# A change to a kernel

A Trainium2 kernel in raw Bass. Each change is traced through the code before it is run; then its result is given, and at the end why.

## The inputs

The reference program's inputs, by name, type and shape:

~~~text
x: float32 [4, 512, 128]
ctx_768: float32 [4, 32, 96]
mask_BxS2_bf1: bool [4, 32]
g_xattn: float32 [2]
g_ffn: float32 [2]
L0_xattn_Wq: float32 [128, 512]
L0_xattn_Wk: float32 [96, 512]
L0_xattn_Wv: float32 [96, 512]
L0_xattn_Wout: float32 [512, 128]
L0_xattn_bout: float32 [128]
L0_ffn_Wg: float32 [128, 8]
L0_ffn_w1: float32 [128, 512]
L0_ffn_w2: float32 [512, 128]
L1_xattn_Wq: float32 [128, 128]
L1_xattn_Wk: float32 [96, 128]
L1_xattn_Wv: float32 [96, 128]
L1_xattn_Wo: float32 [128, 128]
L1_ffn_Wg: float32 [8, 128]
L1_ffn_routing_bias: float32 [8]
L1_ffn_W1: float32 [8, 341, 128]
L1_ffn_W2: float32 [8, 341, 128]
L1_ffn_W3: float32 [8, 128, 341]
L1_ffn_Ws1: float32 [341, 128]
L1_ffn_Ws2: float32 [341, 128]
L1_ffn_Ws3: float32 [128, 341]
~~~

## The kernel

This version passes the check below. Parts that the changes do not touch are left out, as marked.

~~~python
import concourse.bass as bass
from concourse import mybir
from contextlib import ExitStack
ROWS, D = 128, 128
UNITS, TILES = 4, 16
PER_UNIT = TILES // UNITS
UTOK = ROWS * PER_UNIT
KEYS, CTX = 32, 96
HEADS = (8, 16)
HEAD_DIM = (64, 8)
DFF0 = 512
CH0 = DFF0 // ROWS
# ... lines 13 to 35 left out
def flamingo_kernel(nc, x, ctx_wk0, wv0, wq0t, wo0, wkv1, square_w, small, bout, mask, ff0, ew,
# ... lines 37 to 40 left out
    with ctx:
        def sb(name, shape, dt=f32):
            return ctx.enter_context(nc.sbuf_tensor(name, shape, dt))
        def sem(name):
            return ctx.enter_context(nc.semaphore(name))
# ... lines 46 to 51 left out
        GH = [sb(f"g{i}_hi", [ROWS, UNITS, HEADS[i] * KEYS], f32r) for i in range(2)]
        GL = [sb(f"g{i}_lo", [ROWS, UNITS, HEADS[i] * KEYS], f32r) for i in range(2)]
# ... lines 54 to 63 left out
        SC = [arena[:, UTOK * i:UTOK * (i + 1)] for i in range(6)]
        PTS = arena[:, 6 * UTOK:14 * UTOK].rearrange("p (i c n) -> p i c n", i=2, c=4)
        wv0_sb = SC[2]
        ctx_wk0_sb = arena[:, 3 * UTOK:5 * UTOK]
        ctx_sb, wk0_sb = ctx_wk0_sb[0:CTX, 0:ROWS], ctx_wk0_sb[0:CTX, ROWS:ROWS + DFF0]
        wq0_sb, wo0_sb, kT0, vT0 = (arena[:, n * UTOK:(n + 1) * UTOK].rearrange("p (h n) -> p h n", h=4)
# ... lines 70 to 78 left out
        free0 = [t for v in (GH[0][:].bitcast(f32), GL[0][:].bitcast(f32))
# ... lines 80 to 120 left out
        BANK = [ctx.enter_context(nc.psum_tensor(f"bank{i}", [ROWS, 512], f32)) for i in range(8)]
        XT, AUX, OT, OB = BANK[0], BANK[1], BANK[6], BANK[7]
# ... lines 123 to 129 left out
        in_k0, in_wq0, in_wo0, in_wv0 = sem("in_k0"), sem("in_wq0"), sem("in_wo0"), sem("in_wv0")
# ... lines 131 to 138 left out
        k0_ps, v0_ps, k0_sb, v0_sb = sem("k0_ps"), sem("v0_ps"), sem("k0_sb"), sem("v0_sb")
        kv1_ps, kv1_done, kvb_done = sem("kv1_ps"), sem("kv1_done"), sem("kvb_done")
        g_ps = [sem(f"g{i}_ps") for i in range(2)]
        g_hi = [sem(f"g{i}_hi_done") for i in range(2)]
        g_lo = [sem(f"g{i}_lo_done") for i in range(2)]
# ... lines 144 to 160 left out
        x_new = [sem(f"x_new{s}") for s in range(4)]
# ... lines 162 to 167 left out
        wb_in = [sem(f"wb_in{i}") for i in range(EXPERTS + 2)]
        h_ps, v_ps, silu_done, act_done = sem("h_ps"), sem("v_ps"), sem("silu_done"), sem("act_done")
        act_hi, act_lo = sem("act_hi_done"), sem("act_lo_done")
        tail_silu, tail_gated, tail_act = sem("tail_silu"), sem("tail_gated"), sem("tail_act")
        tail_hi, tail_lo, tail_sum, tail_back = sem("tail_hi"), sem("tail_lo"), sem("tail_sum"), sem("tail_back")
        silu_gated, sum_sb, last_slot = sem("silu_gated"), sem("sum_sb"), sem("last_slot_free")
        stored = sem("stored")
        def xt(u):
            return slice(u * UTOK, (u + 1) * UTOK)
        def heads_of(view, n):
            return view.rearrange("p (h j) -> p h j", h=n)
        LAG_EXP, LAG_SUM, LAG_NORM, LAG_PT, LAG_AV, LAG_RES = 1, 1, 2, 3, 4, 5
        PER_STEP = (2, 1)
# ... lines 181 to 199 stand in the diff
            return AUX if (i, u) == (0, 2) else BANK[6 + u % 2]
        def unit_ends(i, t):
            return 0 <= t < STEPS[i] and t % UNIT_STEPS[i] == UNIT_STEPS[i] - 1
        AHEAD, SUM_AT, BACK_AT, RES_AT, EDGE = 3, 2, 1, 4, 5
        HUP, VUP, WORK = (BANK[2], BANK[4]), (BANK[3], BANK[5], BANK[7], AUX), XT
        HALF = UTOK // 2
        HALVES = (slice(0, HALF), slice(HALF, UTOK))
        LAST = UNITS - 1, NG - 1
        def is_last(u, j):
            return isinstance(u, int) and (u, j) == LAST
        TAIL_V, TAIL_BACK = (AUX, XT), (BANK[2], BANK[4])
        def hbank(j):
            return HUP[j % 2]
# ... lines 213 to 225 left out
        def _(sp):
# ... lines 227 to 229 left out
            sp.dma_start(wv0_sb[0:CTX, :], wv0).then_inc(in_wv0, 16)
# ... lines 231 to 238 left out
            for n in range(1, 1 + LOADS):
# ... lines 240 to 242 left out
                elif RAW_OF[n] == 2:
                    sp.wait_ge(o_ps[0], STEPS[0])
                sp.dma_start(raw[RAW_OF[n]][:, 0:PER_LOAD * CCOLS], ew[n - 1]).then_inc(in_ew[n], 16)
            def gate_weights(u):
                sp.wait_ge(wT_sb, u + 1)
                rows = slice(u * EXPERTS, (u + 1) * EXPERTS)
                sp.dma_start(gate_scratch[rows, :], wT).then_inc(w_out, 16)
                sp.wait_ge(w_out, (u + 1) * 16)
                for n in range(EXPERTS + 2):
# ... lines 252 to 254 left out
                    elif n == 5:
# ... lines 256 to 263 left out
            for u in range(UNITS + 1):
                if u < UNITS:
                    gate_weights(u)
                if 1 <= u < UNITS:
                    sp.wait_ge(x_new[3], u)
                    sp.dma_start(out[u - 1], X[:, (u - 1) * PER_UNIT:u * PER_UNIT, :]).then_inc(stored, 16)
            sp.wait_ge(x_new[3], UNITS)
# ... lines 271 to 273 left out
        def _(pool):
# ... lines 275 to 285 left out
            def inverse_std(q):
                pool.wait_ge(ln_var, q + 1)
                nc.gpsimd.tensor_tensor(rs[:, q, :], ve[:, q % 2, :], mhalf[:], ALU.pow).then_inc(ln_inv, 1)
            def split_low_0(part):
                w = slice(*PLAIN0[part])
                if part == 0:
                    pool.wait_ge(raw_rounded, 1)
                last = nc.gpsimd.tensor_tensor(ff0l[:, w], raw[0][:, w], ff0h[:, w].bitcast(f32), ALU.subtract)
                if part == 3:
                    last.then_inc(raw_split, 1)
            def split_low(n):
                pool.wait_ge(raw_rounded, n + 1)
                c = slice((n - 1) * PER_LOAD, n * PER_LOAD)
                nc.gpsimd.tensor_tensor(ewl[:, c, :],
                                        raw[RAW_OF[n]][:, 0:PER_LOAD * CCOLS].rearrange("p (c n) -> p c n", c=PER_LOAD),
                                        ewh[:, c, :].bitcast(f32), ALU.subtract).then_inc(raw_split, 1)
            def attention(i):
                for s in range(STEPS[i] + LAG_NORM):
                    t = s - LAG_NORM
                    if t >= 0:
                        pool.wait_ge(p_rec[i], t + 1)
                        v = heads_of(SC[t % 6], LANES)
                        nc.gpsimd.tensor_tensor(v, v, srec[:, t % 6, :, None].to_broadcast([ROWS, LANES, KEYS]),
                                                ALU.mult).then_inc(p_norm[i], 1)
                    if s < STEPS[i]:
                        pool.wait_ge(s_max[i], s + 1)
                        v = heads_of(SC[s % 6], LANES)
                        nc.gpsimd.tensor_tensor(v, v, smax[:, s % 6, :, None].to_broadcast([ROWS, LANES, KEYS]),
# ... lines 314 to 321 stand in the diff
                    kv1[:, n, None, u * KEYS:(u + 1) * KEYS].to_broadcast([D, HEADS[1], KEYS]),
                    hm_sb[:, :, None].to_broadcast([D, HEADS[1], KEYS]), ALU.mult).then_inc(kvb_done, 1)
# ... lines 324 to 330 stand in the diff
            inverse_std(UNITS)
            for u in range(2):
                spread(KB, 0, u)
                spread(VB, 1, u)
            split_low(1)
            inverse_std(UNITS + 1)
            split_low(2)
            spread(KB, 0, 2)
            spread(VB, 1, 2)
            inverse_std(UNITS + 2)
            split_low(3)
            inverse_std(UNITS + 3)
            split_low(4)
            spread(KB, 0, 3)
            spread(VB, 1, 3)
            inverse_std(UNITS + 4)
            split_low(5)
            split_low(6)
            inverse_std(UNITS + 5)
# ... lines 350 to 355 left out
            def experts(u, j0, j1):
                for j in range(j0, j1):
                    c, r = j % NG, j % 3
                    if is_last(u, j):
                        pool.wait_ge(wb_in[WB_LAST], UNITS * 16)
                        rows = EXPERTS * ENDS
                        for n, cols in enumerate(HALVES):
# ... lines 363 to 365 left out
                    elif c >= FIRST_GATED:
# ... lines 367 to 372 left out
                    elif j == E_RSTD and not isinstance(u, int):
# ... lines 374 to 380 left out
        def _(act_e):
            act_e.dma_start(wq0_sb, wq0t).then_inc(in_wq0, 16)
            act_e.dma_start(X[:, 0:PER_UNIT, :], x[0]).then_inc(in_x[0], 16)
            def round_high(n):
                act_e.wait_ge(in_ew[n], 16)
                if n == 0:
                    nc.scalar.activation(ff0h[:, W20:WG0], raw[0][:, W20:WG0], ACT.Copy)
                    nc.scalar.activation(ff0h[:, WG1:], raw[0][:, WG1:FF0COLS], ACT.Copy).then_inc(raw_rounded, 1)
                else:
                    nc.scalar.activation(ewh[:, (n - 1) * PER_LOAD:n * PER_LOAD, :],
                                         raw[RAW_OF[n]][:, 0:PER_LOAD * CCOLS].rearrange("p (c n) -> p c n", c=PER_LOAD),
                                         ACT.Copy).then_inc(raw_rounded, 1)
            def normalise(tiles):
                act_e.wait_ge(ln_rstd, 1)
                for k in tiles:
# ... lines 396 to 405 left out
            def centred_high(part):
                act_e.wait_ge(w1_ps, part + 1)
                w = slice(0, DFF0) if part == 0 else slice(WG0, WG0 + EXPERTS)
                nc.scalar.activation(ff0h[:, w], AUX[:, 0:DFF0 if part == 0 else EXPERTS], ACT.Copy).then_inc(w1_hi, 1)
            def transposed_high(q):
                act_e.wait_ge(xt_ps, q + 1)
                nc.scalar.activation(xth[:, xt(q % UNITS)], XT[:], ACT.Copy).then_inc(xt_hi, 1)
            def gate_weights_out(n):
# ... lines 414 to 417 left out
                nc.scalar.activation(wT, bank[0:EXPERTS, :], ACT.Copy).then_inc(wT_sb, 1)
# ... lines 419 to 424 left out
            def gate_logits_out(n):
                act_e.wait_ge(glT_ps, n + 1)
                bank = AUX if isinstance(n, int) else WORK
                nc.scalar.activation(glT, bank[0:EXPERTS, :], ACT.Copy).then_inc(glT_sb, 1)
# ... lines 429 to 438 left out
            def early_scores_out(s):
                act_e.wait_ge(s_ps[1], s + 1)
                nc.scalar.activation(SC[s], score_bank(1, s)[:], ACT.Copy).then_inc(s_sb[1], 1)
            def attention(i):
                for s in range(STEPS[i] + LAG_PT):
                    if s < STEPS[i] and (i == 0 or s >= EARLY):
                        u = s // UNIT_STEPS[i]
                        if i == 0 and s % UNIT_STEPS[i] == 0:
                            act_e.wait_ge(ln_inv, u + 1)
                        act_e.wait_ge(s_ps[i], s + 1)
                        if s >= 6:
                            act_e.wait_ge(pt_ps[i], s - 5)
                        if i == 0:
                            w = HEADS[0] * KEYS
                            for n in range(PER_STEP[0]):
                                k = s * PER_STEP[0] % PER_UNIT + n
                                last = nc.scalar.activation(SC[s % 6][:, n * w:(n + 1) * w],
                                                            BANK[2 + s % 2][:, n * w:(n + 1) * w], ACT.Identity,
                                                            scale=rs[:, u, k:k + 1])
# ... lines 458 to 463 stand in the diff
                        gate_logits_out(0)
                    t = s - LAG_EXP
                    if 0 <= t < STEPS[i] and (i, t) != (1, 0):
                        exponential(i, t)
                    if i == 1 and s == STEPS[1] + LAG_PT - 1:
                        silu_of(0, 0)
                    t = s - LAG_PT
                    if t >= 0:
                        act_e.wait_ge(pt_ps[i], t + 1)
                        if i == 1 and t == 0:
                            act_e.wait_ge(raw_split, 1 + LOADS)
                        if t >= 8:
                            act_e.wait_ge(o_ps[2 * i], t - 7)
                        nc.scalar.activation(PT[t % 8], BANK[4 + t % 2][:].rearrange("p (c n) -> p c n", c=4),
                                             ACT.Copy).then_inc(pt_sb[i], 1)
                    if i == 1 and s in (LN_AT, LN_AT + 1):
                        normalise((0, 1) if s == LN_AT else (2, 3))
                    if i == 0:
                        if s in XT_AT[0]:
                            transposed_high(XT_AT[0][s])
# ... lines 484 to 499 left out
                    if i == 1 and s == VW_AT + 2:
                        ffn_tail(UNITS - 1, 2)
# ... lines 502 to 506 left out
            def vw0_out(half):
                act_e.wait_ge(vw_ps[0], half + 1)
                nc.scalar.activation(VW[0][:, 4 * half:4 * half + 4, :],
                                     (AUX, BANK[5])[half][:].rearrange("p (c n) -> p c n", c=4),
                                     ACT.Copy).then_inc(vw_sb[0], 1)
            def ffn_tail(u, part):
                if part == 0:
                    act_e.wait_ge(g_ps[1], u + 1)
                    nc.scalar.activation(GH[1][:, u, :], BANK[5][:], ACT.Copy).then_inc(g_hi[1], 1)
                if part == 2:
                    act_e.wait_ge(vw_ps[1], u + 1)
                    bank = AUX if u == UNITS - 1 else BANK[5]
                    nc.scalar.activation(VW[1][:, 4 * u:4 * u + 4, :], bank[:].rearrange("p (c n) -> p c n", c=4),
                                         ACT.Copy).then_inc(vw_sb[1], 1)
                if part == 1:
                    act_e.wait_ge(o_ps[1], u + 1)
                    if u >= 1:
                        act_e.wait_ge(b_ps[1], u)
                    nc.scalar.activation(oT[:], OT[:], ACT.Copy).then_inc(o1_sb, 1)
            act_e.wait_ge(k0_ps, 1)
            nc.scalar.activation(kT0, BANK[2][:].rearrange("p (h n) -> p h n", h=4), ACT.Identity,
# ... lines 528 to 537 stand in the diff
            attention(0)
            for g in range(2, UNITS * CH0):
                u, c = divmod(g, CH0)
                relu_high(g)
                if c < 3 and u:
# ... lines 543 to 549 stand in the diff
            ffn_tail(UNITS - 1, 0)
            early_scores_out(0)
            transposed_high(2 * UNITS + 1)
            early_scores_out(1)
            exponential(1, 0)
            ffn_tail(UNITS - 1, 1)
            attention(1)
            gate_weights_out(0)
            def high(u, j):
                act_e.wait_ge(act_done, u * NG + (j + 1))
                nc.scalar.activation(acth[:, j % 3, :], vbank(j)[:], ACT.Copy).then_inc(act_hi, 1)
            def sum_out(u):
                act_e.wait_ge(o_ps[3], u + 1)
                nc.scalar.activation(acc, OT[:], ACT.Copy).then_inc(sum_sb, 1)
# ... lines 564 to 568 left out
            def last_high():
                act_e.wait_ge(last_slot, 1)
                for n, cols in enumerate(HALVES):
                    act_e.wait_ge(tail_act, n + 1)
                    nc.scalar.activation(acth[:, LAST[1] % 3, cols], TAIL_V[n][:, cols], ACT.Copy).then_inc(tail_hi, 1)
            def last_sum():
                act_e.wait_ge(o_ps[3], UNITS)
                for cols in HALVES:
                    nc.scalar.activation(acc[:, cols], OT[:, cols], ACT.Copy).then_inc(tail_sum, 1)
            def experts(u, j0, j1):
                for j in range(j0, j1):
                    if is_last(u, j):
                        last_silu()
                    elif j >= 1:
# ... lines 583 to 587 left out
                    if not isinstance(u, int):
# ... lines 589 to 596 left out
                        if j == P_HI:
                            act_e.wait_ge(xt_ps, u + (3 * UNITS + 2))
                            nc.scalar.activation(xth[:, bass.ds((u + 1) * UTOK, UTOK)], XT[:], ACT.Copy
# ... lines 600 to 612 left out
            act_e.wait_ge(x_new[3], UNITS + 1)
            act_e.dma_start(out[UNITS - 1][:, 2:4, :], X[:, TILES - 2:TILES, :]).then_inc(stored, 16)
        @block.vector
        def _(dve):
# ... lines 617 to 621 left out
            def norm_stats(q):
                s, u = divmod(q, UNITS)
                if s == 0:
                    dve.wait_ge(in_x[u], 16)
                else:
                    dve.wait_ge(x_new[s - 1], u + 1)
                if q >= 2:
                    dve.wait_ge(ln_inv, q - 1)
                for k in range(PER_UNIT):
                    last = nc.vector.bn_stats(stats[:, k, :], X[:, u * PER_UNIT + k, :])
                last.then_inc(ln_step, 1)
            def norm_aggregate(q):
                dve.wait_ge(ln_step, 2 * q + 1)
                for k in range(PER_UNIT):
                    last = nc.vector.bn_aggr(mv[:, q % 2, k, 0:2], stats[:, k, :])
                last.then_inc(ln_step, 1)
            def norm_variance(q):
                dve.wait_ge(ln_step, 2 * q + 2)
                nc.vector.reduce_sum(ve[:, q % 2, :], mv[:, q % 2, :, 1:3], AX.X).then_inc(ln_var, 1)
# ... lines 641 to 650 left out
            def centre_wq1():
                dve.wait_ge(in_square, 16)
                nc.vector.reduce_sum(wsum1[:, 0:1], wq1_sb, AX.X).then_inc(w_step, 1)
                dve.wait_ge(w_step, 2)
                nc.vector.tensor_scalar(wsum1[:, 1:2], wsum1[:, 0:1], 1.0 / D, None, ALU.mult).then_inc(w_step, 1)
                dve.wait_ge(w_step, 3)
                nc.vector.tensor_scalar(wq1c[:], wq1_sb, wsum1[:, 1:2], float(HEAD_DIM[1]) ** -0.5, ALU.subtract,
                                        ALU.mult).then_inc(wq1_c, 1)
            def centred_low(part):
                dve.wait_ge(w1_hi, part + 1)
                w = slice(0, DFF0) if part == 0 else slice(WG0, WG0 + EXPERTS)
                nc.vector.tensor_tensor(ff0l[:, w], AUX[:, 0:DFF0 if part == 0 else EXPERTS], ff0h[:, w].bitcast(f32),
                                        ALU.subtract).then_inc(w1_lo, 1)
            def spread(col, n=EXPERTS):
                return col.to_broadcast([ROWS, PER_UNIT, n])
            def top_two(u, part):
                if part == 0:
# ... lines 668 to 674 left out
                    link(last)
                    link(nc.vector.tensor_copy(g4[:, 0, :], fs[:, :, 0]))
                    nc.vector.tensor_tensor(gq[:], fs, spread(g4[:, 0, :, None]), ALU.subtract).then_inc(gate_sub, 1)
                if part == 1:
                    dve.wait_ge(gate_exped, u + 1)
                    nc.vector.reduce_sum(f4[:, 1, :], ge[:, :, 0:2], AX.X)
                    link(nc.vector.reduce_sum(f4[:, 0, :], ge[:], AX.X))
                    link(nc.vector.reciprocal(g4[:, 2, :], f4[:, 0, :]))
                if part == 2:
                    link(nc.vector.tensor_tensor(f4[:, 2, :], f4[:, 1, :], g4[:, 2, :], ALU.mult))
                    link(nc.vector.tensor_scalar(f4[:, 3, :], f4[:, 2, :], F32_EPS, None, ALU.max))
                if part == 3:
                    link(nc.vector.reciprocal(g4[:, 5, :], f4[:, 3, :]))
# ... lines 688 to 700 stand in the diff
                    nc.vector.tensor_tensor(GL[1][:, u, :], BANK[5][:], GH[1][:, u, :].bitcast(f32),
                                            ALU.subtract).then_inc(g_lo[1], 1)
                if c == 2:
                    weighted_residual(u)
            def transposed_low(q):
                dve.wait_ge(xt_hi, q + 1)
                nc.vector.tensor_tensor(xtl[:, xt(q % UNITS)], XT[:], xth[:, xt(q % UNITS)].bitcast(f32),
                                        ALU.subtract).then_inc(xt_lo, 1)
            def largest(i, s):
                dve.wait_ge(s_sb[i], s + 1)
                if i == 1 and s < 6:
                    dve.wait_ge(p_norm[0], STEPS[0])
                nc.vector.reduce_max(smax[:, s % 6, :], heads_of(SC[s % 6], LANES), AX.X).then_inc(s_max[i], 1)
            def attention(i):
# ... lines 715 to 720 stand in the diff
                        norm_scale()
                    t = s - LAG_SUM
                    if 0 <= t < STEPS[i]:
                        dve.wait_ge(p_exp[i], t + 1)
                        nc.vector.reduce_sum(ssum[:, t % 6, :], heads_of(SC[t % 6], LANES), AX.X).then_inc(p_sum[i], 1)
                    if s in AGGR_AT[i]:
                        norm_variance(AGGR_AT[i][s])
                    if 0 <= t < STEPS[i]:
                        dve.wait_ge(p_sum[i], t + 1)
                        nc.vector.reciprocal(srec[:, t % 6, :], ssum[:, t % 6, :]).then_inc(p_rec[i], 1)
                    if s - 2 * i in XT_AT[i]:
# ... lines 732 to 739 stand in the diff
                    t = s - LAG_RES
                    if unit_ends(i, t):
                        residual(2 * i, t // UNIT_STEPS[i])
                    if s in STATS_AT[i]:
                        norm_stats(STATS_AT[i][s])
                    if i == 0:
                        if s == DRAIN:
                            relu_low(0)
                        if s == DRAIN + 1:
                            relu_low(1)
                            transposed_low(UNITS + 1)
                        if s == DRAIN + 2:
                            norm(UNITS)
                        if s == DRAIN + 3:
                            relu_low(2)
                    if i == 1:
                        for part in TAIL_GATES.get(s, ()):
                            top_four(0, part)
            def top_four(n, part):
# ... lines 759 to 761 left out
                if part == 0:
# ... lines 763 to 765 left out
                if part == 1:
# ... lines 767 to 769 left out
                if part == 2:
                    linked(nc.vector.tensor_tensor(gq[:], lg, spread(gs[:, :, 0:1]), ALU.subtract), 3)
                    nc.vector.tensor_tensor(lt, lg, spread(gs[:, :, 3:4]), ALU.is_gt).then_inc(top_sub, 1)
                    dve.wait_ge(top_sub, n + 1)
                if part == 3:
                    linked(nc.vector.tensor_tensor(lp, lg, spread(gs[:, :, 3:4]), ALU.is_equal), 4)
                    linked(nc.vector.reduce_sum(l4[:, 0, :], lt, AX.X), 5)
                if part == 4:
# ... lines 778 to 781 left out
                if part == 5:
                    linked(nc.vector.scalar_tensor_tensor(gr[:], gr[:], 4.0, lp, ALU.is_le, ALU.mult), 8)
                    linked(nc.vector.tensor_tensor(lt, lt, gr[:], ALU.add), 9)
                if part == 6:
# ... lines 786 to 790 left out
                if part == 7:
                    linked(nc.vector.tensor_tensor(lp, ge[:], lt, ALU.mult), 13)
                    linked(nc.vector.reduce_sum(l4[:, 1, :], lp, AX.X), 14)
                if part == 8:
# ... lines 795 to 799 left out
            def relu_low(g):
                dve.wait_ge(h0_hi, g + 1)
                nc.vector.scalar_tensor_tensor(actl[:, g % 3, :], HBANK[g % 3][:], 0.0,
                                               acth[:, g % 3, :].bitcast(f32), ALU.max,
                                               ALU.subtract).then_inc(h0_lo, 1)
            def norm(q):
                norm_stats(q)
                norm_aggregate(q)
                norm_variance(q)
            def residual(s, u):
                xu = X[:, u * PER_UNIT:(u + 1) * PER_UNIT, :]
                dve.wait_ge(o_ps[s], (u + 1) * UNIT_STEPS[s // 2])
                dve.wait_ge(tanh_done, 1)
                nc.vector.scalar_tensor_tensor(xu, obank(s // 2, u)[:].rearrange("p (k d) -> p k d", k=PER_UNIT),
                                               tg[:, s // 2:s // 2 + 1], xu, ALU.mult, ALU.add).then_inc(x_new[s], 1)
            def activation(u, j):
                dve.wait_ge(v_ps, u * NG + (j + 1))
                if j % NG < FIRST_GATED:
                    dve.wait_ge(silu_done, u * NG + (j + 1))
                else:
                    dve.wait_ge(silu_gated, u * GATED + (j // NG * GATED + j % NG - FIRST_GATED + 1))
                nc.vector.tensor_tensor(vbank(j)[:], silu[:, j % 3, :], vbank(j)[:], ALU.mult).then_inc(act_done, 1)
# ... lines 822 to 840 stand in the diff
            dve.wait_ge(in_small, 48)
            dve.wait_ge(consts, 8)
            nc.vector.tensor_scalar(mask_b[0:1, :], mask_i[:], 1.0, -LOWEST_BF16, ALU.subtract,
                                    ALU.mult).then_inc(mask_done, 1)
            top_two(0, 1)
            norm_stats(UNITS + 1)
            top_two(0, 2)
            top_two(0, 3)
            norm_aggregate(UNITS + 1)
            norm_variance(UNITS + 1)
# ... lines 851 to 860 stand in the diff
            ffn_tail(0, 2)
            relu_low(CH0 + 3)
            top_two(1, 2)
# ... lines 864 to 875 stand in the diff
                    if c == 1:
                        transposed_low(UNITS + u + 1)
                        top_two(u, 0)
                    if c == 2:
                        top_two(u, 1)
                        ffn_tail(u - 1, 2)
                    if c == 3:
                        if u == UNITS - 1:
                            ffn_tail(u, 0)
                            largest(1, 0)
                            transposed_low(2 * UNITS + 1)
                            largest(1, 1)
                        top_two(u, 2)
                        top_two(u, 3)
                    if c == CH0 - 1 and u < UNITS - 1:
                        norm_stats(UNITS + u + 3)
# ... lines 892 to 904 left out
            def prepare(n, j):
# ... lines 906 to 909 left out
                if j == P_LO:
                    dve.wait_ge(xt_hi, n + (3 * UNITS + 1))
                    xs = bass.ds(n * UTOK, UTOK)
                    nc.vector.tensor_tensor(xtl[:, xs], XT[:], xth[:, xs].bitcast(f32), ALU.subtract).then_inc(xt_lo, 1)
                for part, at in enumerate(GATE_STEPS):
                    if j == at:
                        top_four(n, part)
            def expert_residual(u):
                dve.wait_ge(b_ps[3], u + 1)
                xu = X[:, bass.ds(u * PER_UNIT, PER_UNIT), :]
                nc.vector.scalar_tensor_tensor(xu, WORK[:].rearrange("p (k d) -> p k d", k=PER_UNIT), tg[:, 3:4], xu,
                                               ALU.mult, ALU.add).then_inc(x_new[3], 1)
            def experts(u, j0, j1):
                for j in range(j0, j1):
# ... lines 924 to 927 left out
                    elif j >= 1:
# ... lines 929 to 945 left out
            def last_low(n):
                cols = HALVES[n]
                dve.wait_ge(tail_hi, n + 1)
                nc.vector.tensor_tensor(actl[:, LAST[1] % 3, cols], TAIL_V[n][:, cols],
                                        acth[:, LAST[1] % 3, cols].bitcast(f32), ALU.subtract).then_inc(tail_lo, 1)
            def last_residual(n):
                dve.wait_ge(tail_back, n + 1)
                xs = X[:, TILES - 4 + 2 * n:TILES - 2 + 2 * n, :]
                nc.vector.scalar_tensor_tensor(xs, TAIL_BACK[n][:, 0:HALF].rearrange("p (k d) -> p k d", k=2), tg[:, 3:4],
                                               xs, ALU.mult, ALU.add).then_inc(x_new[3], 1)
            def low(u, j):
                dve.wait_ge(act_hi, u * NG + (j + 1))
                nc.vector.tensor_tensor(actl[:, j % 3, :], vbank(j)[:], acth[:, j % 3, :].bitcast(f32),
                                        ALU.subtract).then_inc(act_lo, 1)
            experts(0, 0, 2)
            dve.wait_ge(x_new[2], UNITS)
# ... lines 962 to 974 left out
        def _(pe):
# ... lines 976 to 980 left out
            def transpose_x(q):
                s, u = divmod(q, UNITS)
                if s == 0:
                    pe.wait_ge(in_x[u], 16)
                elif q < LNS:
                    pe.wait_ge(x_new[s - 1], u + 1)
                else:
                    pe.wait_ge(xn_done, 1)
                if q >= 1:
                    pe.wait_ge(xt_lo, q)
                for k in range(PER_UNIT):
                    last = nc.tensor.transpose(XT[:, k * ROWS:(k + 1) * ROWS],
                                               X[:, u * PER_UNIT + k, :] if q < LNS else xn[:, k, :], ident)
                last.then_inc(xt_ps, 1)
            def transpose_back(u):
                pe.wait_ge(o1_sb, u + 1)
                if u >= 1:
                    pe.wait_ge(x_new[1], u)
                else:
                    pe.wait_ge(x_new[0], UNITS)
                for k in range(PER_UNIT):
                    last = nc.tensor.transpose(OB[:, k * ROWS:(k + 1) * ROWS], oT[:, k * ROWS:(k + 1) * ROWS],
                                               ident)
                last.then_inc(b_ps[1], 1)
            def scores(i, s):
                cols = HEADS[i] * KEYS
                u = s // UNIT_STEPS[i]
                if s % UNIT_STEPS[i] == 0:
# ... lines 1009 to 1014 stand in the diff
                    t = s * PER_STEP[i] + n
                    tok = slice(t * ROWS, (t + 1) * ROWS)
                    bank = score_bank(i, s)[:, n * cols:(n + 1) * cols]
                    nc.tensor.matmul(bank, xth[:, tok], GH[i][:, u, :], start=True, stop=False)
                    nc.tensor.matmul(bank, xth[:, tok], GL[i][:, u, :], start=False, stop=False)
                    last = nc.tensor.matmul(bank, xtl[:, tok], GH[i][:, u, :], start=False, stop=(i == 0))
                if i == 1:
                    last = nc.tensor.matmul(
                        bank, first_row[:],
                        mask_b[:, u * KEYS:(u + 1) * KEYS].rearrange("p (h j) -> p h j", h=1).to_broadcast([ROWS, HEADS[1], KEYS]),
                        start=False, stop=True)
                last.then_inc(s_ps[i], 1)
            def attention(i, begin_next):
                nch = HEADS[i] // 4
                for s in range(STEPS[i] + LAG_AV):
# ... lines 1030 to 1034 left out
                    elif t in (0, 1):
                        pe.wait_ge(vw_sb[1], UNITS - 1)
                        pe.wait_ge(g_lo[1], UNITS)
                    if 0 <= t < STEPS[i]:
# ... lines 1039 to 1041 left out
                        for c in range(4):
                            last = nc.tensor.transpose(BANK[4 + t % 2][:, c * ROWS:(c + 1) * ROWS],
# ... lines 1044 to 1046 left out
                    if 0 <= t < STEPS[i]:
# ... lines 1048 to 1051 left out
                        elif at == 0 and u >= 2:
                            pe.wait_ge(x_new[2 * i], u - 1)
                        elif t == 0 and i == 1:
                            pe.wait_ge(o1_sb, UNITS)
                        elif i == 1 and (at, u) == (0, 1):
                            pe.wait_ge(x_new[1], UNITS)
# ... lines 1058 to 1067 left out
                    if s in XT_AT[i]:
                        transpose_x(XT_AT[i][s])
            def make_kv0(w, bank, done):
                for h in range(4):
                    last = nc.tensor.matmul(bank[:, h * ROWS:(h + 1) * ROWS], w[0:CTX, h * ROWS:(h + 1) * ROWS],
                                            ctx_sb, start=True, stop=True)
                last.then_inc(done, 1)
            pe.wait_ge(in_k0, 16)
            make_kv0(wk0_sb, BANK[2], k0_ps)
            pe.wait_ge(in_square, 16)
            transpose_x(0)
            pe.wait_ge(wq0_c, 1)
            pe.wait_ge(k0_sb, 1)
            for h in range(HEADS[0]):
                rows = slice(h % 2 * 64, h % 2 * 64 + 64)
                last = nc.tensor.matmul(BANK[6 + h % 2][:, (h // 2) * ROWS:(h // 2 + 1) * ROWS],
                                        wq0_sb[rows, h // 2, :], kT0[rows, h // 2, :], start=True, stop=True)
            last.then_inc(g_ps[0], 1)
            pe.wait_ge(in_kv1, 16)
            for n in range(2):
# ... lines 1088 to 1095 stand in the diff
                pe.wait_ge(consts, 4)
                pe.wait_ge(v0_sb, 1)
                for u in (2 * half, 2 * half + 1):
                    for h in range(HEADS[0]):
                        n, k = u % 2 * 2 + h // 4, h % 4
                        rows = slice(h % 2 * 64, h % 2 * 64 + 64)
                        bank = (AUX, BANK[5])[u // 2]
                        o = bank[k * KEYS:(k + 1) * KEYS, n * ROWS:(n + 1) * ROWS]
                        if h == 0:
                            nc.tensor.matmul(o, ones_f[:, 0:KEYS], bo_sb[:], start=True, stop=False)
                        last = nc.tensor.matmul(o, vT0[rows, h // 2, u * KEYS:(u + 1) * KEYS], wo0_sb[rows, h // 2, :],
                                                start=(h > 0), stop=True)
                last.then_inc(vw_ps[0], 1)
            def up0(g):
# ... lines 1110 to 1119 left out
                w = slice(c * ROWS, (c + 1) * ROWS)
                product(HBANK[g % 3][:], (ff0h[:, w], ff0l[:, w]), (xth[:, xt(u)], xtl[:, xt(u)])).then_inc(h0_ps, 1)
            def down0(g):
                u, c = divmod(g, CH0)
                pe.wait_ge(h0_lo, g + 1)
                if c == 0:
                    if u >= 1:
                        pe.wait_ge(o1_sb, u)
                    else:
                        pe.wait_ge(x_new[0], 1)
                        pe.wait_ge(raw_split, 1)
                w = slice(W20 + c * D, W20 + (c + 1) * D)
# ... lines 1132 to 1134 left out
            def gate_logits(u):
                if u >= 1:
                    pe.wait_ge(gate_step, u * TOP_STEPS)
                else:
                    pe.wait_ge(x_new[0], 3)
                w = slice(WG0, WG0 + EXPERTS)
                for k in range(PER_UNIT):
                    tok = slice(u * UTOK + k * ROWS, u * UTOK + (k + 1) * ROWS)
# ... lines 1143 to 1145 left out
            def make_g1(u):
# ... lines 1147 to 1151 left out
                nc.tensor.matmul(BANK[5][:], wq1c[:], KB[:, u, :], start=True, stop=True).then_inc(g_ps[1], 1)
            def make_vw1(u):
                pe.wait_ge(kvb_done, 2 * u + 2)
                if u < UNITS - 1:
                    pe.wait_ge(g_lo[1], u + 1)
                else:
                    pe.wait_ge(gate_step, UNITS * TOP_STEPS)
                bank = BANK[5] if u < UNITS - 1 else AUX
                for c in range(4):
                    last = nc.tensor.matmul(bank[:, c * ROWS:(c + 1) * ROWS], VB[:, u, c * ROWS:(c + 1) * ROWS],
                                            wo1_sb, start=True, stop=True)
                last.then_inc(vw_ps[1], 1)
            def centre_w1(part):
                if part == 0:
                    pe.wait_ge(in_ew[0], 16)
                    pe.wait_ge(cmat_done, 1)
                    pe.wait_ge(vw_sb[0], 1)
                else:
                    pe.wait_ge(w1_lo, 1)
                w = slice(0, DFF0) if part == 0 else slice(WG0, WG0 + EXPERTS)
# ... lines 1172 to 1179 stand in the diff
                    centre_w1((s - C_AT) // 2)
                if DRAIN <= s < DRAIN + 3:
                    up0(s - DRAIN)
                if s == DRAIN + 1:
                    transpose_x(UNITS + 1)
                if s == DRAIN + 2:
                    down0(0)
                    up0(3)
                if s == DRAIN + 3:
                    gate_logits(0)
            pe.wait_ge(g_lo[0], 2)
            pe.wait_ge(consts, 4)
            attention(0, begin_ffn)
            for g in range(1, UNITS * CH0):
# ... lines 1194 to 1212 left out
            def last_up():
# ... lines 1214 to 1216 left out
                w = slice(ROWS, 2 * ROWS)
                for n, cols in enumerate(HALVES):
                    xs = slice(first + cols.start, first + cols.stop)
                    if n == 1:
                        pe.wait_ge(x_new[3], UNITS - 1)
                    product(TAIL_V[n][:, cols], (ewh[:, c, w], ewl[:, c, w]), (xth[:, xs], xtl[:, xs])).then_inc(v_ps, 1)
            def last_down():
                c, r, w = LAST[1], LAST[1] % 3, slice(2 * ROWS, 3 * ROWS)
                for n, cols in enumerate(HALVES):
# ... lines 1226 to 1228 left out
                for n, cols in enumerate(HALVES):
# ... lines 1230 to 1232 left out
            def last_back():
                pe.wait_ge(tail_silu, 2)
                for n in range(2):
                    pe.wait_ge(tail_sum, n + 1)
                    for k in range(2):
                        cols = slice(n * HALF + k * ROWS, n * HALF + (k + 1) * ROWS)
                        last = nc.tensor.transpose(TAIL_BACK[n][:, k * ROWS:(k + 1) * ROWS], acc[:, cols], ident)
                    last.then_inc(tail_back, 1)
            def up(u, j):
# ... lines 1242 to 1252 left out
                if isinstance(u, int) and u == 0 and j == 2:
                    pe.wait_ge(x_new[2], UNITS)
# ... lines 1255 to 1261 left out
                for k, (bank, done) in enumerate(((hbank(j), h_ps), (vbank(j), v_ps))):
                    w = slice(k * ROWS, (k + 1) * ROWS)
                    product(bank[:], (ewh[:, c, w], ewl[:, c, w]), xs).then_inc(done, 1)
            def down(u, j):
# ... lines 1266 to 1274 left out
                elif c == 0:
                    pe.wait_ge(x_new[2], UNITS)
                w = slice(2 * ROWS, 3 * ROWS)
# ... lines 1278 to 1282 left out
                elif isinstance(u, int) and u == UNITS - 1 and j == NG - 4:
# ... lines 1284 to 1299 left out
            def gate_logits_t(n, bank):
                w = slice(WG1, FF0COLS)
# ... lines 1302 to 1401 left out
~~~

## The check

Each version is built for the chip and then run in the instruction-level simulator with its race detector on. The run must end, and the outputs must be finite and agree with the reference within bounds. A version can fail by a data race, a semaphore race, a deadlock, NaN or inf, wrong values, a read of memory that it has not written, or a refusal by the build. The simulator fills memory that was never written with NaN and refuses most reads of bytes that still belong to an earlier tile.

## Change 1, to the kernel above

~~~diff
--- before.py
+++ after.py
@@ -181,19 +181,19 @@
         STEPS = tuple(TILES // n for n in PER_STEP)
         UNIT_STEPS = tuple(PER_UNIT // n for n in PER_STEP)
         LANES = 4 * ROWS // KEYS
-        STATS_AT = ({0: 2, 2: 3}, {2: 2 * UNITS + 2, 4: 2 * UNITS + 3, 8: 2 * UNITS + 4})
-        AGGR_AT = ({0: 1, 1: 2, 3: 3}, {3: 2 * UNITS + 2, 5: 2 * UNITS + 3, 9: 2 * UNITS + 4})
-        XT_AT = ({0: 1, 2: 2, 4: 3, 7: 4}, {1: 2 * UNITS + 2, 5: 2 * UNITS + 3, 12: 2 * UNITS + 4})
+        STATS_AT = ({1: 2, 3: 3}, {5: 2 * UNITS + 2, 6: 2 * UNITS + 3, 8: 2 * UNITS + 4})
+        AGGR_AT = ({2: 2, 4: 3}, {6: 2 * UNITS + 2, 7: 2 * UNITS + 3, 9: 2 * UNITS + 4})
+        XT_AT = ({2: 2, 4: 3, 7: 4}, {2: 2 * UNITS + 2, 6: 2 * UNITS + 3, 12: 2 * UNITS + 4})
         TAIL_GLT, TAIL_GLT_SB, TAIL_GL, TAIL_EXP, TAIL_WT = 15, 16, 16, 17, 18
         TAIL_GATES = {17: (0, 1, 2), 18: (3, 4, 5, 6, 7, 8)}
         LN_AT, C_AT = 10, 3
         TOP_STEPS = 9
+        G0_PARTS = slice(0, 1), slice(1, UNITS)
         HBANK = BANK[2:5]
         VW_AT = 2
         EARLY = 2
         def score_bank(i, s):
             return BANK[4] if (i, s) == (1, 1) else BANK[2 + (s + i) % 2]
-        SPLIT_AT = {4: 0, 5: 1, 6: 2, 8: 3}
         ROUND_AT = {2: 2, 3: 3, 4: 4, 7: 5, 8: 6, 11: 7, 12: 8}
         DRAIN = STEPS[0]
         def obank(i, u):
@@ -314,8 +314,6 @@
                                                 ALU.subtract).then_inc(s_sub[i], 1)
                     if s in AGGR_AT[i]:
                         inverse_std(AGGR_AT[i][s])
-                    if i == 0 and s in SPLIT_AT:
-                        split_low_0(SPLIT_AT[s])
             def spread(dst, n, u):
                 nc.gpsimd.tensor_tensor(
                     heads_of(dst[:, u, :], HEADS[1]),
@@ -324,7 +322,10 @@
             pool.wait_ge(in_square, 16)
             nc.gpsimd.tensor_scalar(cmat[:], ident, 1.0 / D, None, ALU.subtract).then_inc(cmat_done, 1)
             inverse_std(0)
+            inverse_std(1)
             attention(0)
+            for part in range(4):
+                split_low_0(part)
             pool.wait_ge(kv1_done, 1)
             pool.wait_ge(in_square, 16)
             pool.wait_ge(pt_ps[0], STEPS[0] - 2)
@@ -458,6 +459,8 @@
                         else:
                             last = nc.scalar.activation(SC[s % 6], score_bank(i, s)[:], ACT.Copy)
                         last.then_inc(s_sb[i], 1)
+                        if i == 0 and s == 1:
+                            transposed_high(1)
                         if i == 1 and s - 1 in XT_AT[1]:
                             transposed_high(XT_AT[1][s - 1])
                     if i == 1 and s == TAIL_GLT_SB:
@@ -528,10 +531,12 @@
                                  scale=float(HEAD_DIM[0]) ** -0.5).then_inc(k0_sb, 1)
             transposed_high(0)
             act_e.wait_ge(g_ps[0], 1)
-            for n in range(2):
-                nc.scalar.activation(
-                    GH[0][:].rearrange("p b (h i j) -> p b h i j", h=4, i=2)[:, :, :, n, :],
-                    BANK[6 + n][:].rearrange("p (h b j) -> p b h j", h=4, b=UNITS), ACT.Copy).then_inc(g_hi[0], 1)
+            for blocks in G0_PARTS:
+                for n in range(2):
+                    nc.scalar.activation(
+                        GH[0][:].rearrange("p b (h i j) -> p b h i j", h=4, i=2)[:, blocks, :, n, :],
+                        BANK[6 + n][:].rearrange("p (h b j) -> p b h j", h=4, b=UNITS)[:, blocks],
+                        ACT.Copy).then_inc(g_hi[0], 1)
             act_e.wait_ge(kv1_ps, 1)
             nc.scalar.activation(kv1[:], BANK[3][:, 0:2 * ROWS].rearrange("p (i n) -> p i n", i=2),
                                  ACT.Copy).then_inc(kv1_done, 1)
@@ -543,7 +548,7 @@
                     ffn_tail(u - 1, c)
                 if c == 2 and u:
                     transposed_high(UNITS + u + 1)
-                if c == (2 if u else 3):
+                if c == 3:
                     first_gate_exp(u)
                 if g in ROUND_AT:
                     round_high(ROUND_AT[g])
@@ -688,13 +693,14 @@
                     link(nc.vector.scalar_tensor_tensor(f4[:, 0, :], f4[:, 2, :], tg[:, 2:3], g4[:, 5, :],
                                                         ALU.mult, ALU.mult))
                     link(nc.vector.tensor_tensor(w0[:, u % 2, :], f4[:, 0, :], rs[:, UNITS + u, :], ALU.mult))
-            def weighted_residual(u):
+            def weighted_residual(u, tiles=range(PER_UNIT)):
                 dve.wait_ge(b_ps[1], u + 1)
-                for k in range(PER_UNIT):
+                for k in tiles:
                     xk = X[:, u * PER_UNIT + k, :]
                     last = nc.vector.scalar_tensor_tensor(xk, OB[:, k * ROWS:(k + 1) * ROWS], w0[:, u % 2, k:k + 1],
                                                           xk, ALU.mult, ALU.add)
-                last.then_inc(x_new[1], 1)
+                if k == PER_UNIT - 1:
+                    last.then_inc(x_new[1], 1)
             def ffn_tail(u, c):
                 if c == 0:
                     dve.wait_ge(g_hi[1], u + 1)
@@ -715,6 +721,13 @@
                 for s in range(STEPS[i] + LAG_RES):
                     if s < STEPS[i] and (i == 0 or s >= EARLY):
                         largest(i, s)
+                    if i == 0 and s == 0:
+                        dve.wait_ge(v0_ps, 1)
+                        nc.vector.tensor_copy(vT0, BANK[4][:].rearrange("p (h n) -> p h n", h=4)).then_inc(v0_sb, 1)
+                    if i == 0 and s == 1:
+                        transposed_low(1)
+                    if i == 0 and s == 3:
+                        centre_wq1()
                     if s in AGGR_AT[i]:
                         norm_aggregate(AGGR_AT[i][s])
                     if i == 1 and s == LN_AT:
@@ -732,8 +745,8 @@
                         transposed_low(XT_AT[i][s - 2 * i])
                     if i == 0 and s in (C_AT + 1, C_AT + 3):
                         centred_low((s - C_AT) // 3)
-                    if i == 1 and s == 2:
-                        ffn_tail(UNITS - 1, 2)
+                    if i == 1 and s in (3, 4):
+                        weighted_residual(UNITS - 1, (0, 1) if s == 3 else (2, 3))
                     if i == 1 and s == STEPS[1] + LAG_RES - 1:
                         dve.wait_ge(pt_ps[1], STEPS[1])
                         activation(0, 0)
@@ -822,19 +835,19 @@
             dve.wait_ge(eps_set, 1)
             centre_wq0()
             norm_stats(0)
-            transposed_low(0)
             norm_aggregate(0)
             norm_variance(0)
-            centre_wq1()
-            for n in range(2):
-                dve.wait_ge(g_hi[0], n + 1)
-                v = GL[0][:].rearrange("p b (h i j) -> p b h i j", h=4, i=2)[:, :, :, n, :]
-                w = GH[0][:].bitcast(f32).rearrange("p b (h i j) -> p b h i j", h=4, i=2)[:, :, :, n, :]
-                nc.vector.tensor_tensor(v, BANK[6 + n][:].rearrange("p (h b j) -> p b h j", h=4, b=UNITS), w,
-                                        ALU.subtract).then_inc(g_lo[0], 1)
-            dve.wait_ge(v0_ps, 1)
-            nc.vector.tensor_copy(vT0, BANK[4][:].rearrange("p (h n) -> p h n", h=4)).then_inc(v0_sb, 1)
+            transposed_low(0)
             norm_stats(1)
+            for part, blocks in enumerate(G0_PARTS):
+                for n in range(2):
+                    dve.wait_ge(g_hi[0], 2 * part + n + 1)
+                    v = GL[0][:].rearrange("p b (h i j) -> p b h i j", h=4, i=2)[:, blocks, :, n, :]
+                    w = GH[0][:].bitcast(f32).rearrange("p b (h i j) -> p b h i j", h=4, i=2)[:, blocks, :, n, :]
+                    nc.vector.tensor_tensor(v, BANK[6 + n][:].rearrange("p (h b j) -> p b h j", h=4, b=UNITS)[:, blocks],
+                                            w, ALU.subtract).then_inc(g_lo[0], 1)
+            norm_aggregate(1)
+            norm_variance(1)
             attention(0)
             relu_low(CH0 - 1)
             top_two(0, 0)
@@ -851,10 +864,8 @@
             relu_low(CH0)
             ffn_tail(0, 0)
             relu_low(CH0 + 1)
+            norm(UNITS + 2)
             transposed_low(UNITS + 2)
-            norm_stats(UNITS + 2)
-            norm_aggregate(UNITS + 2)
-            norm_variance(UNITS + 2)
             top_two(1, 0)
             relu_low(CH0 + 2)
             top_two(1, 1)
@@ -864,12 +875,13 @@
             top_two(1, 3)
             ffn_tail(1, 0)
             norm(UNITS + 3)
-            norm_stats(UNITS + 4)
             for u in range(2, UNITS):
                 for c in range(CH0):
                     relu_low(u * CH0 + c)
                     if c == 0:
-                        if u > 2:
+                        if u == 2:
+                            norm_stats(UNITS + 4)
+                        else:
                             ffn_tail(u - 1, 0)
                         norm_aggregate(UNITS + u + 2)
                         norm_variance(UNITS + u + 2)
@@ -1009,6 +1021,8 @@
                     pe.wait_ge(xt_lo, 2 * i * UNITS + u + 1)
                     if i == 1:
                         pe.wait_ge(g_lo[1], u + 1)
+                    elif u == 1:
+                        pe.wait_ge(g_lo[0], 4)
                 if s >= 2:
                     pe.wait_ge(s_sb[i], s - 1)
                 for n in range(PER_STEP[i]):
@@ -1088,8 +1102,6 @@
                 last = nc.tensor.matmul(BANK[3][:, n * ROWS:(n + 1) * ROWS], wkv1_sb[:, n, :], ctx_sb, start=True,
                                         stop=True)
             last.then_inc(kv1_ps, 1)
-            pe.wait_ge(in_wv0, 16)
-            make_kv0(wv0_sb, BANK[4], v0_ps)
             def make_vw0(half):
                 pe.wait_ge(in_wo0, 16)
                 pe.wait_ge(in_small, 48)
@@ -1172,8 +1184,12 @@
                 nc.tensor.matmul(AUX[:, 0:DFF0 if part == 0 else EXPERTS], cmat[:], raw[0][:, w], start=True,
                                  stop=True).then_inc(w1_ps, 1)
             def begin_ffn(s):
-                if s in (0, 1):
-                    make_vw0(s)
+                if s == 1:
+                    pe.wait_ge(in_wv0, 16)
+                    make_kv0(wv0_sb, BANK[4], v0_ps)
+                    transpose_x(1)
+                if s in (1, 2):
+                    make_vw0(s - 1)
                 if s == 0:
                     pe.wait_ge(kv1_done, 1)
                 if s in (C_AT, C_AT + 2):
~~~

### Trace

1. Hunks in order.
- Schedules: `STATS_AT`, `AGGR_AT` and `XT_AT` move, entries for q=1 go, `G0_PARTS` comes, `SPLIT_AT` goes.
- Pool: `split_low_0` moves after `attention(0)`, and `inverse_std(1)` before it.
- ACT: `transposed_high(1)` at s=1; the `GH[0]` copy becomes four instructions on BANK[6]/BANK[7]; `first_gate_exp` always at c==3.
- DVE: `weighted_residual` takes tiles. The vT0 copy and `centre_wq1` move into `attention(0)`, where `transposed_low(1)` is now called at s=1. Unit 3's weighted residual moves to s=3,4. The `GL[0]` work becomes four instructions, and some norms are reordered.
- PE: `g_lo[0]` ≥ 4 at u=1; `make_kv0(wv0_sb, BANK[4], v0_ps)` and `transpose_x(1)` move to `begin_ffn(1)`; `make_vw0` moves to s=1,2.

2. Norm counts. `ln_step` runs: stats(0) 1, aggregate(0) 2, stats(1) 3, aggregate(1) 4. `norm_aggregate(1)` waits for 3 and `norm_variance(1)` for 4. Stats(2) at s=1 gives 5, and aggregate(2) at s=2 waits for 5. Stats(3) at s=3 gives 7, awaited at s=4. `stats` is rewritten by stats(1) only after `norm_variance(0)` waited for 2. Slot `ve[:, 0]` is rewritten by q=2 after `norm_stats(2)` waited `ln_inv` ≥ 1. Counts agree.

3. Does Pool's early `inverse_std(1)` block? It waits `ln_var` ≥ 2, raised by DVE before its `attention(0)`. Before that DVE needs, among others, `in_x[1]`, `xt_hi` 1 and `g_hi[0]` 4, and ACT raises the last two with nothing from Pool from `inverse_std(1)` on. ACT at s=2 needs `ln_inv` 2, and at s=4 needs 3 from Pool's s=2 trip; DVE's s=2 trip supplies `ln_var` 3. No cycle.

4. G0 bytes. Part 0 is block 0, part 1 is blocks 1 to 3. PE enters with `g_lo[0]` ≥ 2, so both head halves of block 0 exist; scores s=0,1 use u=0. At s=2, u=1 and `pe.wait_ge(g_lo[0], 4)` covers units 1 to 3. BANK[6] is next written by the AV product at s=4 (`LAG_AV` 4), after that wait. Each operand has partition plus (b, h, j), with equal shapes on all sides.

5. G0 banks. ACT reads 6, 7, 6, 7. DVE starts on BANK[6] after `g_hi[0]` ≥ 1. Can ACT's third copy read BANK[6] while DVE's first subtract reads it? No printed wait orders them. The old code had one read of each bank per engine, ordered by `g_hi`. These are two reads of disjoint columns, so no byte conflict arises. The Trainium skill's PSUM page states that two different engines on one bank × quadrant collide, read against read included, with an error status. On silicon this is a real exposure. Whether this check's detector counts two reads cannot be read from the code; this stays open.

6. wv0 is in SC[2]. `make_kv0` now runs in PE's trip 1. ACT writes SC[2] at s=2 after `s_ps[0]` ≥ 3, raised by scores(0,2), a later matmul. Matmuls complete in program order per the TensorE page, so the wv0 and ctx reads (SC[3]) are finished. `in_wv0` ≥ 16 moved with the call.

7. BANK[4] and vT0. DVE at s=0 waits `v0_ps` 1 after `largest(0, 0)`. PE reaches it after scores(0,1), which needs only `kv1_done` from `begin_ffn(0)`. `make_vw0(0)` waits `v0_sb` 1, so the BANK[4] transposes at s=3 come after the read. The exact arena slots of vT0 and wo0 are on a left-out line. If they lie in the PT area, the first PT write follows `pt_ps[0]` ≥ 1 at s=3, later than `make_vw0(1)` at s=2.

8. Is there a cycle through `transpose_x(1)`? It needs `in_x[1]` and `xt_lo` 1, both earlier. ACT at s=1 waits `xt_ps` 2, which PE gives before `make_vw0(0)`. DVE at s=1 waits `xt_hi` 2. PE's scores(0,2) needs `xt_lo` 2, with nothing later than those. ACT's calls of `vw0_out` are left out; even at trips 0 and 1, half 0 needs `v0_sb` besides loads and `consts`, and half 1 needs `xt_lo` 2, which follows `transposed_high(1)`. Transposes q=2 and 3 at s=2, 4 precede scores 4 and 6.

9. `centre_wq1` at s=3 keeps its `w_step` waits of 2 and 3; no other `w_step` producer is visibly inserted. `make_g1` comes later, though its waits are left out. `split_low_0` still waits `raw_rounded` 1; its consumer `down0(0)` waits `raw_split` 1. Pool's `attention(0)` needs nothing from `down0`, so it finishes and reaches the split.

10. Gate exp at c==3. DVE at c==2 calls `top_two(u, 1)` and waits `gate_exped` u+1. ACT must first do `relu_high(4u+3)`, which needs `up0(4u+3)`. With up0 three ahead (`down0(0); up0(3)`), that needs `down0(4u)` and `h0_lo` 4u+1, made at c==0. ACT's `ffn_tail(u-1, 2)` needs `vw_ps[1]` u, which depends on `g_lo[1]` u, issued earlier. For u=1, `relu_high(7)` needs `down0(4)`, and DVE has already done `relu_low(CH0)` to `relu_low(CH0 + 2)`. This does not close into a cycle on the printed lines; the PE loop body is left out.

11. FFN norms. `norm(UNITS + 2)` waits `ln_inv` 5 from Pool's `inverse_std(UNITS)`, which does not need `xt_lo` 7. `norm_stats(8)` at u=2, c=0 precedes `norm_aggregate(8)`; at u=3 the else branch keeps `ffn_tail(2, 0)`, as `u > 2` did.

12. Tail of unit 3. Tiles 0,1 at s=3, tiles 2,3 at s=4; only k=3 increments, so `x_new[1]` reaches 4 once. `transpose_x(11)` in PE trip 6 waits for 4, `norm_stats(11)` is at s=6, and the BANK[7] AV write at t=4 (s=8) waits `x_new[1]` ≥ UNITS. `transpose_x(10)` at s=2 is rounded by ACT at s=3 and DVE at s=4; scores at s=8 wait for 11. q=11 goes 6, 7, 8, before s=12. Stats/aggregate pairs 10 at 5/6, 11 at 6/7, 12 at 8/9 never overlap in `stats`. `norm_stats(12)` needs `ln_inv` 11 from Pool's trip 6, already fed.

13. Weighing: every moved producer has a closing wait. The riskiest new access is the interleaved ACT and DVE reading of BANK[6]/BANK[7] in step 5: its bytes are closed by `dve.wait_ge(g_hi[0], 2 * part + n + 1)`, but its bank use is not. Next is SC[2], closed by `s_ps[0]` ≥ 3. A failure, if any, would most likely be a bank conflict there; since both sides only read, the forecast is that the version passes.

Verdict before the run: it passes the check (chance of passing: 66 in 100).

### Result

The version failed with a data race.

~~~text
PsumBankConflict: PSUM bank conflict (core 0): DVE READ(bank6) and the earlier Activation READ(bank6) both use PSUM bank 6, partitions 0-31, and nothing orders them: the earlier instruction is Activation instruction #7 and engine DVE is only synchronized with Activation instructions through #5.
Prior Instruction I-524 : ACT Activation out=[dt.float32r@g0_hi_set+256:[[1024, 128], [64, 12], [1, 32]]] in=[dt.float32@bank6_set+32:[[512, 128], [32, 3], [128, 4], [1, 32]], 0, 1, 0] func=ActivationFunctionType.Copy  update:S[g0_hi_done]++1
Current Instruction I-1191 : DVE TensorTensor wait:S[g0_hi_done]>=1 out=[dt.float32r@g0_lo_set:[[1024, 128], [64, 4], [1, 32]]] in=[dt.float32@bank6_set:[[512, 128], [128, 4], [1, 32]], dt.float32@g0_hi_set:[[1024, 128], [64, 4], [1, 32]]] op=AluOpType.subtract  update:S[g0_lo_done]++1
~~~

## Trying a fix

Step 5 found this fault: the DVE subtract I-1191 reads `BANK[6]` on `g_hi[0]` ≥ 1, knowing Activation only through #5, while I-524, #7, is ACT's third copy, also from bank 6. `BANK[7]` has the same slip, so each bank must wait for ACT's last copy.

~~~diff
--- before.py
+++ after.py
@@ -842,5 +842,5 @@
             for part, blocks in enumerate(G0_PARTS):
                 for n in range(2):
-                    dve.wait_ge(g_hi[0], 2 * part + n + 1)
+                    dve.wait_ge(g_hi[0], n + len(G0_PARTS) + 1)
                     v = GL[0][:].rearrange("p b (h i j) -> p b h i j", h=4, i=2)[:, blocks, :, n, :]
                     w = GH[0][:].bitcast(f32).rearrange("p b (h i j) -> p b h i j", h=4, i=2)[:, blocks, :, n, :]
~~~

The threshold becomes 3 for `BANK[6]` and 4 for `BANK[7]`, the counts at which ACT's second copy of each bank is done. Both parts' `GH[0]` bytes are covered as well. ACT raises all four without needing `g_lo[0]`, so no cycle arises, and PE still starts on `g_lo[0]` ≥ 2. The remaining risk is a second fault that this one hid, in the moved `make_kv0`, `make_vw0` or gate exp, which rest partly on left-out lines. Chance of passing: 80 in 100.

The patched version passed the check.

The run confirms that waits of 3 and 4 on `g_hi[0]` pass the check; the patched version was not run on a chip. The patch cures the fault, but each of DVE's part 0 subtracts now starts only after ACT's part 1 copy of the same bank; the first can still run beside ACT's fourth copy, which reads `BANK[7]`. The cause's "each bank must wait for ACT's last copy" is too strong: ACT's third and fourth copies could instead wait for `g_lo[0]` ≥ 1 and 2.

## Why change 1 failed

The deciding rule is in the Trainium skill's PSUM page: two different engines on one bank × quadrant must be kept apart, reads against reads included, whatever the columns. Before the change ACT read each of the two banks once, and DVE's wait on `g_hi[0]` put its only read afterwards.

A chip would be exposed too: when such reads overlap, that page reports an error status and mostly wrong data. Whether these two reads overlap on silicon was not tested.

The trace in hindsight. Step 5 found the exact pair: "No printed wait orders them." It even gave the silicon rule, then left the matter open because "Whether this check's detector counts two reads cannot be read from the code". The check as stated names data races but not PSUM bank conflicts, so the detector's rule was indeed not printed; but the rule that step 5 quoted includes reads against reads, so an unordered pair of this kind weighed toward a failure.

Step 13 then assumed without support that "since both sides only read" the version passes, and its "every moved producer has a closing wait" answers a different question. The line it credits, `dve.wait_ge(g_hi[0], 2 * part + n + 1)`, orders DVE after the ACT copy of the same part, not against ACT's later copy from the same bank. In the patched version the threshold also covers that later copy.

Step 5's question named BANK[6] alone; BANK[7] had the same gap, between ACT's fourth copy and DVE's second subtract.

To carry over. When one copy out of a PSUM bank is split into parts and a second engine reads the same bank, check that every pair of their reads is ordered one way or the other, including a later part's copy against an earlier part's read. Disjoint columns and read-only access do not excuse two engines in one bank × quadrant.
